# A change to a kernel

A Trainium2 kernel in Tile for eight cores. Each change is traced through the code before it is run; then its result is given, and at the end why.

## The inputs

From the reference program:

~~~python
kernel_name = 'mk_early_fusion_d1_tok_img768_r4_19c204'
~~~

The reference program's inputs, by name, type and shape, before any split over the cores:

~~~text
x: bfloat16 [16, 3, 96, 96]
txt: bfloat16 [16, 77, 192]
L0_tok_proj_w: bfloat16 [192, 768]
L0_tok_proj_b: bfloat16 [192]
L0_attn_w_qkv: bfloat16 [192, 576]
L0_attn_b_qkv: bfloat16 [576]
L0_attn_scale: bfloat16 [12]
L0_attn_w_proj: bfloat16 [192, 192]
L0_attn_b_proj: bfloat16 [192]
L0_ffn_posembed: bfloat16 [16, 192]
L0_ffn_pos_w: bfloat16 [192, 192]
L0_ffn_pos_b: bfloat16 [192]
L0_ffn_gate_w: bfloat16 [192, 192]
L0_ffn_gate_b: bfloat16 [192]
L0_ffn_eg_w: bfloat16 [16, 96, 192]
L0_ffn_eu_w: bfloat16 [16, 96, 192]
L0_ffn_ed_w: bfloat16 [16, 192, 192]
L0_ffn_sg_w: bfloat16 [192, 384]
L0_ffn_su_w: bfloat16 [192, 384]
L0_ffn_sd_w: bfloat16 [384, 192]
L0_ffn_ln_g: bfloat16 [192]
L0_ffn_ln_b: bfloat16 [192]
L0_ffn_m1_w: bfloat16 [192, 192]
L0_ffn_m1_b: bfloat16 [192]
L0_ffn_m2_w: bfloat16 [192, 192]
L0_ffn_m2_b: bfloat16 [192]
~~~

## The kernel

This version passes the check below. Parts that the changes do not touch are left out, as marked.

~~~python
import concourse.bass as bass
from concourse import mybir
A = mybir.AluOpType
F = mybir.ActivationFunctionType
X = mybir.AxisListType.X
f32 = mybir.dt.float32
bf = mybir.dt.bfloat16
h16 = mybir.dt.float16
i32 = mybir.dt.int32
PSUM = bass.MemoryType.PSUM
# ... lines 11 to 19 stand in the diff
    steps = []
    p = 1
    while p < n:
        k = p
        while k >= 1:
            comps = []
            for j in range(k % p, n - k, 2 * k):
                for i in range(k):
                    a, b = i + j, i + j + k
                    g = a // (2 * p)
                    if g == b // (2 * p) and b < real and g * 2 * p + p < real:
                        comps.append((a, b))
            steps.append((k, comps))
            k //= 2
        p *= 2
    need = set(range(keep))
    out = []
    for k, c in reversed(steps):
        cc = [(a, b, a in need, b in need) for a, b in c if a in need or b in need]
        for a, b, _, _ in cc:
# ... lines 40 to 43 left out
def patterns(idx):
    idx = sorted(idx)
    runs = []
    for x in idx:
        if runs and runs[-1][0] + runs[-1][1] == x:
            runs[-1][1] += 1
        else:
            runs.append([x, 1])
    res = []
    i = 0
    while i < len(runs):
        s, l = runs[i]
        st, c = 0, 1
        if i + 1 < len(runs) and runs[i + 1][1] == l:
            st = runs[i + 1][0] - s
            c = 2
            while i + c < len(runs) and runs[i + c][1] == l and runs[i + c][0] - runs[i + c - 1][0] == st:
                c += 1
        res.append([s, st, c, l])
        i += c
    out = []
    i = 0
    while i < len(res):
        s, st, c, l = res[i]
        m, big = 1, 0
        while i + m < len(res) and res[i + m][1:] == [st, c, l] and (m == 1 or res[i + m][0] - res[i + m - 1][0] == big):
            if m == 1:
                big = res[i + 1][0] - s
            m += 1
        out.append((s, big, m, st, c, l))
        i += m
    return out
def wire_ap(base, pat, shift, T):
    s, big, m, st, c, l = pat
    dims = [list(base.ap[0])]
    if m > 1:
        dims.append([big * T, m])
    if c > 1:
        dims.append([st * T, c])
    dims.append([1, l * T])
    return bass.AP(tensor=base.tensor, offset=base.offset + (s + shift) * T, ap=dims)
def lin_ap(base, pat, start, T):
    s, big, m, st, c, l = pat
    dims = [list(base.ap[0])]
    if m > 1:
        dims.append([c * l * T, m])
    if c > 1:
        dims.append([l * T, c])
    dims.append([1, l * T])
# ... lines 93 to 98 stand in the diff
    ins = {k: v[tuple(slice(None) for _ in v.shape)] for k, v in ins.items()}
    V, S, G, PE = nc.vector, nc.scalar, nc.gpsimd, nc.tensor
    g = lambda n: ins["L0_ffn_" + n]
    at = lambda n: ins["L0_attn_" + n]
    out = outs[0][:, :, :]
    es = contextlib.ExitStack()
    with es:
        es.enter_context(nc.allow_low_precision(reason="fp16 activations"))
        cp = es.enter_context(tc.tile_pool(name="const", bufs=1))
        wk = es.enter_context(tc.tile_pool(name="work", bufs=2))
        def kload(name, ap, nf, bias=None, eng=nc.sync):
            t = cp.tile([97 if bias is not None else 96, 2, nf], bf, name=name)
            eng.dma_start(out=t[0:96], in_=ap.rearrange("(c k) n -> k c n", k=96))
            if bias is not None:
                eng.dma_start(out=t[96:97, 1, :], in_=bias.unsqueeze(0))
            return t
        xim = [cp.tile([48, 6, 96], bf, name=f"xim{b}") for b in range(2)]
        txt = [cp.tile([77, 192], bf, name=f"txt{b}") for b in range(2)]
        pw = cp.tile([96, 2, 768], bf, name="pw")
# ... lines 118 to 131 left out
        gw = kload("gw", g("gate_w"), 192)
        gb = cp.tile([1, 192], bf, name="gb")
        nc.sync.dma_start(out=gb[:], in_=g("gate_b").unsqueeze(0))
        wp = kload("wp", at("w_proj"), 192, at("b_proj"))
        big = cp.tile([128, 384], bf, name="big")
        G.memset(big[:], 0.0)
        G.affine_select(out=big[:, :], in_=big[:, :], compare_op=A.not_equal, fill=1.0, base=128, pattern=[[-1, 384]], channel_multiplier=1)
        ident = big[:, 128:256]
        id96 = big[0:96, 128:224]
        shiftm = big[0:77, 128 - 36:128 - 36 + NT]
        idh = cp.tile([128, 128], h16, name="idh")
        G.tensor_copy(out=idh[:], in_=ident)
        nidh = cp.tile([128, 128], h16, name="nidh")
        G.tensor_scalar(out=nidh[:], in0=ident, scalar1=-1.0, scalar2=1.0, op0=A.mult, op1=A.mult)
        id4 = cp.tile([NT, 4, NT], bf, name="id4")
        G.tensor_copy(out=id4[:], in_=big[0:NT, 128:128 + NT].unsqueeze(1).broadcast_to([NT, 4, NT]))
        maskd = cp.tile([NT, NT], bf, name="maskd")
        G.memset(maskd[:], 0.0)
        G.affine_select(out=maskd[:], in_=maskd[:], compare_op=A.not_equal, fill=-1e30, base=0, pattern=[[-1, NT]], channel_multiplier=1)
        G.memset(maskd[0:1, 0:1], 0.0)
        ones = cp.tile([NT, NT], h16, name="ones")
        G.memset(ones[:], 1.0)
        ind = cp.tile([1, NT], bf, name="ind")
        G.memset(ind[:], 0.0)
        G.memset(ind[:, 0:36], 1.0)
        mhalf = cp.tile([128, 1], f32, name="mhalf")
        G.memset(mhalf[:], -0.5)
        hm = cp.tile([96, 2, 6], f32, name="hm")
        G.memset(hm[:], 1.0)
        G.affine_select(out=hm[:], in_=hm[:], compare_op=A.is_ge, fill=0.0, base=0, pattern=[[0, 2], [-16, 6]], channel_multiplier=1)
        G.affine_select(out=hm[:], in_=hm[:], compare_op=A.is_ge, fill=0.0, base=15, pattern=[[0, 2], [16, 6]], channel_multiplier=-1)
        qm = cp.tile([96, 2, 6], f32, name="qm")
# ... lines 164 to 190 stand in the diff
        pwT = cp.tile([48, 16, 192], bf, name="pwT")
        for q in range(4):
            ps = PS([48, 4, 2, 96], bf, "pst")
            for k in range(4):
                for c in range(2):
                    PE.transpose(ps[:, k, c, :], pw[:, c, :].rearrange("e (k w) -> e k w", w=16)[:, :, 4 * q + k], id96)
            dst = pwT[:, 4 * q:4 * q + 4, :].rearrange("k a n -> k (a n)")
            src = ps[:].rearrange("k a c n -> k (a c n)")
            if q % 2:
                S.copy(out=dst, in_=src)
            else:
                V.tensor_copy(out=dst, in_=src)
        def gate_prep():
            pT = wk.tile([97, 2, 16], bf, name="pT")
            G.memset(pT[96:97], 1.0)
            ps = PS([96, 2, 16], bf, "psp")
            for c in range(2):
                PE.transpose(ps[:, c, :], pose[:, 96 * c:96 * c + 96], big[0:16, 128:144])
            V.tensor_copy(out=pT[0:96], in_=ps[:])
            pl = PS([16, 192], f32, "pl")
            PE.matmul(pl[:], lhsT=pT[0:96, 0, :], rhs=posw[0:96, 0, :], start=True, stop=False)
            PE.matmul(pl[:], lhsT=pT[:, 1, :], rhs=posw[:, 1, :], start=False, stop=True)
            mx = wk.tile([16, 1], f32, name="pmx")
            V.tensor_reduce(out=mx[:], in_=pl[:], axis=X, op=A.max, negate=True)
            pe = wk.tile([16, 192], f32, name="pe")
            sm = wk.tile([16, 1], f32, name="psm")
            S.activation(out=pe[:], in_=pl[:], func=F.Exp, bias=mx[:], accum_out=sm[:])
            V.reciprocal(out=sm[:], in_=sm[:])
            V.tensor_scalar_mul(out=pe[:], in0=pe[:], scalar1=sm[:])
            pst = PS([96, 2, 16], f32, "pst2")
            for c in range(2):
                PE.transpose(pst[:, c, :], pe[:, 96 * c:96 * c + 96], id32[0:16, 0:16])
            peT = cp.tile([96, 2, 16], f32, name="peT")
            V.tensor_copy(out=peT[:], in_=pst[:])
            vv = wk.tile([96, 2], f32, name="vvs")
            sq = wk.tile([96, 2, 192], f32, name="gsq")
            for c in range(2):
                S.activation(out=sq[:, c, :], in_=gw[:, c, :], func=F.Square, accum_out=vv[:, c:c + 1])
            p2 = wk.tile([96, 2, 16], f32, name="p2")
            V.tensor_tensor(out=p2[:], in0=peT[:], in1=peT[:], op=A.mult)
            bsq = wk.tile([1, 192], f32, name="bsq")
            bv = wk.tile([1, 1], f32, name="bv")
            S.activation(out=bsq[:], in_=gb[:], func=F.Square, accum_out=bv[:])
            pv = PS([1, 16], f32, "pv")
            for c in range(2):
                PE.matmul(pv[:], lhsT=vv[:, c:c + 1], rhs=p2[:, c, :], start=(c == 0), stop=(c == 1))
            ce = wk.tile([1, 16], f32, name="ce")
            V.tensor_scalar(out=ce[:], in0=pv[:], scalar1=bv[:], scalar2=0.81 / 192, op0=A.add, op1=A.mult)
            half = wk.tile([1, 16], f32, name="half")
            G.memset(half[:], 0.5)
            G.tensor_tensor(out=ce[:], in0=ce[:], in1=half[:], op=A.pow)
            brow = wk.tile([1, 16, 192], f32, name="brow")
            V.tensor_tensor(out=brow[:], in0=gb[:].unsqueeze(1).broadcast_to([1, 16, 192]), in1=ce[:].unsqueeze(2).broadcast_to([1, 16, 192]), op=A.subtract)
            we = cp.tile([97, 2, 16, 192], f32, name="we")
            nc.sync.dma_start(out=we[96:97, 1], in_=brow[:])
# ... lines 246 to 252 stand in the diff
                PE.transpose(ps[:, c, 0:NT], src[:, 96 * c:96 * c + 96], idt[0:NT, 0:NT])
            return ps[:, :, 0:NT]
        def attention(b):
            hp = PS([NT, 192], f32, "hp")
            PE.matmul(hp[:], lhsT=shiftm, rhs=txt[b][:], start=True, stop=False)
            for w in range(16):
                PE.matmul(hp[0:36, :], lhsT=xim[b][:].rearrange("p n (m w) -> p n m w", w=16)[:, :, :, w], rhs=pwT[:, w, :], start=False, stop=False)
            PE.matmul(hp[:], lhsT=ind[:], rhs=pb[:], start=False, stop=True)
            h = wk.tile([NT, 192], f32, name="h")
            S.copy(out=h[:], in_=hp[:])
            xn = wk.tile([NT, 192], h16, name="xn")
            layernorm(h[:], xn[:], 1e-5)
            xt = xnT[b]
            S.copy(out=xt[0:96], in_=transpose2(xn, h16, idh))
            yield
            qk = PS([96, 4, NT], f32, "qk")
            for i in (2, 3, 0, 1):
                PE.matmul(qk[:, i, :], lhsT=wq[0:96, 0, 96 * i:96 * i + 96], rhs=xt[0:96, 0, :], start=True, stop=False)
# ... lines 271 to 279 left out
            vp = PS([NT, 192], f32, "vp")
# ... lines 281 to 300 left out
            for bk in range(3):
                st = PS([NT, 4, NT], f32, "st")
                PE.matmul(st[:], lhsT=maskd[:], rhs=id4[:], start=True, stop=False)
                p = 0
                for c, h0, h1 in HS[bk]:
                    PE.matmul(st[:, p:p + h1 - h0, :], lhsT=qks[:, 2 + c, :], rhs=qe[:, c, h0:h1, :], start=False, stop=False)
                    p += h1 - h0
                PE.matmul(st[:], lhsT=ones[:], rhs=dgs[bk][:], start=False, stop=True)
                S.activation(out=PT[:, 4 * bk:4 * bk + 4, :], in_=st[:], func=F.Exp)
            o = PS([NT, 12, 17], f32, "o")
            for hh in range(12):
                PE.matmul(o[:, hh, :], lhsT=PT[:, hh, :], rhs=vaug[b][:, hh, :], start=True, stop=True)
            yield
            rd = wk.tile([NT, 12], f32, name="rd")
            V.reciprocal(out=rd[:], in_=o[:, :, 16])
            on = wk.tile([NT, 12, 16], h16, name="on")
            V.tensor_tensor(out=on[:], in0=o[:, :, 0:16], in1=rd[:].unsqueeze(2).broadcast_to([NT, 12, 16]), op=A.mult)
            S.copy(out=oT[b][0:96], in_=transpose2(on[:].rearrange("t h d -> t (h d)"), h16, idh))
# ... lines 319 to 340 stand in the diff
        nc.sync.dma_start(out=sdw[:], in_=g("sd_w").rearrange("(c k) n -> k c n", k=128))
        egu = cp.tile([96, 2, NE, 192], bf, name="egu")
        nc.sync.dma_start(out=egu[:, 0], in_=g("eg_w").rearrange("e k n -> k e n"))
        nc.sync.dma_start(out=egu[:, 1], in_=g("eu_w").rearrange("e k n -> k e n"))
        edw = cp.tile([96, NE, 2, 192], bf, name="edw")
        for c in range(2):
            nc.sync.dma_start(out=edw[:, :, c, :], in_=g("ed_w")[:, 96 * c:96 * c + 96, :].rearrange("e k n -> k e n"))
        m1 = kload("m1", g("m1_w"), 192)
        m2 = kload("m2", g("m2_w"), 192, g("m2_b"))
        cols = cp.tile([96, 3, 2], f32, name="cols")
        cols16 = cp.tile([96, 3, 2], bf, name="cols16")
# ... lines 352 to 557 stand in the diff
~~~

## The check

Each version is built for the chip and then run in the instruction-level simulator with its race detector on. The run must end, and the outputs must be finite and agree with the reference within bounds. A version can fail by a data race, a semaphore race, a deadlock, NaN or inf, wrong values, a read of memory that it has not written, or a refusal by the build. The simulator fills memory that was never written with NaN and refuses most reads of bytes that still belong to an earlier tile. Tile gives a tile its slot at its first write; tiles of one tag take their slots in the order in which the code first writes them, while other ready work may be reordered; a deadlock over slots is found when the kernel is built.

## Change 1, to the kernel above

~~~diff
--- before.py
+++ after.py
@@ -11,9 +11,12 @@
 NT = 113
 NE = 16
 ALL = ("core_a", "core_b", "hbm")
-STREAMS = [("P", 5), ("E", 7), ("D", 4)]
-f32r = mybir.dt.float32r
-EVEN = 96
+STREAMS = [("P", [("A", e) for e in range(0, 4)]), ("P", [("A", e) for e in range(4, 8)]), ("P", [("A", e) for e in range(8, 12)]),
+           ("E", [("A", e) for e in range(12, 16)]), ("E", [("B", e) for e in range(0, 4)]),
+           ("D", [("B", e) for e in range(4, 8)]), ("D", [("C", e) for e in range(0, 4)] + [("Z", 0)])]
+PEC = 0.83
+LAT = 100
+ETYPES = {"V": mybir.EngineType.DVE, "G": mybir.EngineType.Pool, "S": mybir.EngineType.Activation, "T": mybir.EngineType.PE}
 def input_shard_spec():
     return {"x": (ALL, None, None, None), "txt": (ALL, None, None)}
 def sort_steps(real=192, n=256, keep=96):
@@ -93,6 +96,95 @@
     return bass.AP(tensor=base.tensor, offset=base.offset + start * T, ap=dims)
 def pat_len(pat):
     return pat[2] * pat[4] * pat[5]
+class Plan:
+    def __init__(self, res):
+        self.ops = []
+        self.res = res
+    def add(self, eng, n, deps, fn, acq=None, rel=None, fixed=0):
+        c = {"V": 1.0417, "G": 2.156, "S": 0.833, "T": PEC}[eng] * n + {"V": 65, "G": 52, "S": 95, "T": 12}[eng] + fixed
+        self.ops.append((eng, c, [d for d in deps if d is not None], fn, acq, rel))
+        return len(self.ops) - 1
+    def order(self):
+        import heapq
+        ops = self.ops
+        n = len(ops)
+        succ = [[] for _ in range(n)]
+        indeg = [0] * n
+        for i, o in enumerate(ops):
+            for d in set(o[2]):
+                succ[d].append(i)
+                indeg[i] += 1
+        cp = [0] * n
+        for i in range(n - 1, -1, -1):
+            cp[i] = ops[i][1] + LAT + max([cp[j] for j in succ[i]], default=0)
+        free_at = dict.fromkeys("VGST", 0)
+        ready = {e: [] for e in "VGST"}
+        res = dict(self.res)
+        for i in range(n):
+            if indeg[i] == 0:
+                heapq.heappush(ready[ops[i][0]], (-cp[i], i))
+        ev, seq, now, done = [], [], 0, 0
+        while done < n:
+            for e in "VGST":
+                if free_at[e] <= now and ready[e]:
+                    held, pick = [], None
+                    while ready[e]:
+                        c = heapq.heappop(ready[e])
+                        a = ops[c[1]][4]
+                        if a and res[a] == 0:
+                            held.append(c)
+                            continue
+                        pick = c[1]
+                        break
+                    for h in held:
+                        heapq.heappush(ready[e], h)
+                    if pick is not None:
+                        if ops[pick][4]:
+                            res[ops[pick][4]] -= 1
+                        free_at[e] = now + ops[pick][1]
+                        seq.append(pick)
+                        heapq.heappush(ev, (free_at[e], 0, pick))
+            assert ev, "deadlock"
+            now, kind, i = heapq.heappop(ev)
+            if kind == 0:
+                done += 1
+                if ops[i][5]:
+                    res[ops[i][5]] += 1
+                heapq.heappush(ev, (now + LAT, 1, i))
+            else:
+                for j in succ[i]:
+                    indeg[j] -= 1
+                    if indeg[j] == 0:
+                        heapq.heappush(ready[ops[j][0]], (-cp[j], j))
+        return seq
+    def emit(self):
+        for i in self.order():
+            self.ops[i][3]()
+def chunks(idx, n):
+    res = []
+    for s0, bg, m, st, c, l in patterns(idx):
+        if m * c == 1:
+            for o in range(0, l, n):
+                res.append((s0 + o, 0, 1, 0, 1, min(n, l - o)))
+            continue
+        per = max(1, n // l)
+        if m > 1 and c <= per:
+            k = max(1, per // c)
+            for o in range(0, m, k):
+                res.append((s0 + o * bg, bg, min(k, m - o), st, c, l))
+        else:
+            for i in range(m):
+                for o in range(0, c, per):
+                    res.append((s0 + i * bg + o * st, 0, 1, st, min(per, c - o), l))
+    return res
+def flat_like(t, n, dst):
+    base = t[:, 0:n]
+    dims = [list(base.ap[0])]
+    stride = n
+    for d in list(dst.shape)[1:]:
+        stride //= d
+        dims.append([stride, d])
+    return bass.AP(tensor=base.tensor, offset=base.offset, ap=dims)
 def kernel(tc, ins, outs):
     import contextlib
     nc = tc.nc
@@ -164,27 +256,30 @@
         V.tensor_tensor(out=qm[:], in0=hm[:], in1=scl[:].rearrange("p (c h) -> p c h", c=2), op=A.mult)
         id32 = cp.tile([128, 128], f32, name="id32")
         G.tensor_copy(out=id32[:], in_=ident)
-        h2 = [cp.tile([NT, 192], f32, name=f"h2_{b}") for b in range(2)]
-        zTh = [cp.tile([96, 2, NT], h16, name=f"zTh{b}") for b in range(2)]
+        zero = cp.tile([1, 384], bf, name="zero")
+        G.memset(zero[:], 0.0)
+        h2 = [cp.tile([128, 192], f32, name=f"h2_{b}") for b in range(2)]
+        zTh = cp.tile([96, 2, 226], h16, name="zTh")
+        zT = cp.tile([97, 2, 226], f32, name="zT")
         vaug = [cp.tile([NT, 12, 17], h16, name=f"vaug{b}") for b in range(2)]
         xnT = [cp.tile([97, 2, NT], h16, name=f"xnT{b}") for b in range(2)]
         oT = [cp.tile([97, 2, NT], h16, name=f"oT{b}") for b in range(2)]
-        zT = [cp.tile([97, 2, NT], f32, name=f"zT{b}") for b in range(2)]
         for b in range(2):
             G.memset(vaug[b][:], 1.0)
             G.memset(xnT[b][96:97], 1.0)
             G.memset(oT[b][96:97], 1.0)
-            G.memset(zT[b][96:97].bitcast(f32), 1.0)
+        G.memset(zT[96:97], 1.0)
         def layernorm(src, dst, eps):
-            st = wk.tile([NT, 6], f32, name="bst")
-            mv = wk.tile([NT, 2], f32, name="bmv")
-            V.bn_stats(out=st[:], in_=src)
-            V.bn_aggr(out=mv[:], in_=st[:])
-            ve = wk.tile([NT, 1], f32, name="bve")
-            V.tensor_scalar_add(out=ve[:], in0=mv[:, 1:2], scalar1=eps)
-            rs = wk.tile([NT, 1], f32, name="brs")
-            G.tensor_tensor(out=rs[:], in0=ve[:], in1=mhalf[0:NT, :], op=A.pow)
-            V.tensor_scalar(out=dst, in0=src, scalar1=mv[:, 0:1], scalar2=rs[:], op0=A.subtract, op1=A.mult)
+            R = src.shape[0]
+            st = wk.tile([128, 6], f32, name="bst")[0:R]
+            mv = wk.tile([128, 2], f32, name="bmv")[0:R]
+            V.bn_stats(out=st, in_=src)
+            V.bn_aggr(out=mv, in_=st)
+            ve = wk.tile([128, 1], f32, name="bve")[0:R]
+            V.tensor_scalar_add(out=ve, in0=mv[:, 1:2], scalar1=eps)
+            rs = wk.tile([128, 1], f32, name="brs")[0:R]
+            G.tensor_tensor(out=rs, in0=ve, in1=mhalf[0:R, :], op=A.pow)
+            V.tensor_scalar(out=dst, in0=src, scalar1=mv[:, 0:1], scalar2=rs, op0=A.subtract, op1=A.mult)
         pa_cm = tc.tile_pool(name="psA", bufs=8, space=PSUM)
         pa = pa_cm.__enter__()
         PS = lambda shape, dt, name: pa.tile(shape, dt, name=name, tag="w")
@@ -246,7 +341,7 @@
             for e in range(16):
                 for c in range(2):
                     G.tensor_scalar(out=we[0:96, c, e, :], in0=gw[:, c, :], scalar1=peT[:, c, e:e + 1], scalar2=1.0, op0=A.mult, op1=A.mult)
-            return we
+            return we, peT
         def transpose2(src, dt, idt):
             ps = PS([96, 2, 128], dt, "ptr")
             for c in range(2):
@@ -319,22 +414,21 @@
             pp = PS([NT, 192], f32, "pp")
             PE.matmul(pp[:], lhsT=oT[b][0:96, 0, :], rhs=wp[0:96, 0, :], start=True, stop=False)
             PE.matmul(pp[:], lhsT=oT[b][:, 1, :], rhs=wp[:, 1, :], start=False, stop=True)
-            V.tensor_tensor(out=h2[b][:], in0=pp[:], in1=h[:], op=A.add)
+            V.tensor_tensor(out=h2[b][0:NT], in0=pp[:], in1=h[:], op=A.add)
             yield
             z = wk.tile([NT, 192], f32, name="z")
-            layernorm(h2[b][:], z[:], 1e-5)
+            layernorm(h2[b][0:NT], z[:], 1e-5)
             tr = transpose2(z, f32, id32)
-            S.copy(out=zT[b][0:96], in_=tr)
-            V.tensor_copy(out=zTh[b][:], in_=tr)
-            yield z
+            S.copy(out=zT[0:96, :, NT * b:NT * b + NT], in_=tr)
+            V.tensor_copy(out=zTh[:, :, NT * b:NT * b + NT], in_=tr)
+            yield
         gens = [attention(0), attention(1)]
-        zs = [None, None]
-        we = None
+        we = peT = None
         for stage in range(6):
             for b in range(2):
-                zs[b] = next(gens[b])
+                next(gens[b])
             if stage == 0:
-                we = gate_prep()
+                we, peT = gate_prep()
         sgw = kload("sgw", g("sg_w"), 384)
         suw = kload("suw", g("su_w"), 384)
         sdw = cp.tile([128, 3, 192], bf, name="sdw")
@@ -352,206 +446,284 @@
         for i, n in enumerate(("ln_g", "ln_b", "m1_b")):
             nc.sync.dma_start(out=cols16[:, i, :], in_=g(n).rearrange("(c k) -> k c", k=96))
         G.tensor_copy(out=cols[:], in_=cols16[:])
+        gwf = cp.tile([97, 2, 192], f32, name="gwf")
+        G.tensor_copy(out=gwf[0:96], in_=gw[:])
+        gb32 = cp.tile([1, 192], f32, name="gb32")
+        G.tensor_copy(out=gb32[:], in_=gb[:])
+        nc.sync.dma_start(out=gwf[96:97, 1, :], in_=gb32[:])
+        h2r = [h2[0], cp.tile([128, 192], f32, name="h2B")]
+        nc.sync.dma_start(out=h2r[0][NT:128, :], in_=h2[1][0:15, :])
+        nc.sync.dma_start(out=h2r[1][0:98, :], in_=h2[1][15:NT, :])
+        xz = cp.tile([97, 2, 16, 2], f32, name="xz")
+        G.memset(xz[96:97], 1.0)
+        for c in range(2):
+            G.tensor_tensor(out=xz[0:96, c], in0=peT[:, c, :].unsqueeze(2).broadcast_to([96, 16, 2]), in1=zT[0:96, c, 224:226].unsqueeze(1).broadcast_to([96, 16, 2]), op=A.mult)
+        zrow = {k: cp.tile([128, 192], h16, name="zrow" + k) for k in "ABC"}
+        zrow["Z"] = cp.tile([32, 192], h16, name="zrowZ")
+        zz = cp.tile([96, 2, 16, 2], h16, name="zz")
+        G.tensor_copy(out=zz[:], in_=zTh[:, :, 224:226].unsqueeze(2).broadcast_to([96, 2, 16, 2]))
+        for kind in "ABCZ":
+            ps = PS([128, 192], f32, "zrp")
+            for c in range(2):
+                dst = lambda p0, p1: ps[p0:p1, 96 * c:96 * c + 96]
+                if kind == "A":
+                    PE.matmul(dst(0, 128), lhsT=zTh[:, c, 0:128], rhs=idh[0:96, 0:96], start=True, stop=True)
+                elif kind == "B":
+                    for i in range(2):
+                        PE.matmul(dst(64 * i, 64 * i + 64), lhsT=zTh[:, c, 128:192], rhs=idh[0:96, 0:96], start=True, stop=True)
+                elif kind == "C":
+                    for i in range(4):
+                        PE.matmul(dst(32 * i, 32 * i + 32), lhsT=zTh[:, c, 192:224], rhs=idh[0:96, 0:96], start=True, stop=True)
+                else:
+                    PE.matmul(dst(0, 32), lhsT=zz[:, c].rearrange("p e t -> p (e t)"), rhs=idh[0:96, 0:96], start=True, stop=True)
+            (S.copy if kind in "AC" else V.tensor_copy)(out=zrow[kind][:], in_=ps[0:32] if kind == "Z" else ps[:])
         streams = []
+        for si, (kind, colz) in enumerate(STREAMS):
+            T = len(colz)
+            D = cp.tile([128, 192, T], f32, name=f"D{si}")
+            tmp = cp.tile([128, 96, T], f32, name=f"tmp{si}") if kind != "E" else None
+            D16 = D[:].rearrange("p w t -> p (w t)").bitcast(h16).rearrange("p (w t two) -> p w t two", t=T, two=2)
+            streams.append(dict(kind=kind, T=T, cols=colz, D=D, D16=D16, tmp=tmp, i=si))
         nk = 0
-        for b in range(2):
-            e0 = 0
-            for kind, T in STREAMS:
-                si = len(streams)
-                D = cp.tile([NT, 192, T], f32, name=f"D{si}")
-                tmp = cp.tile([NT, 96, T], f32, name=f"tmp{si}") if kind != "E" else None
-                D16 = D[:].rearrange("p w t -> p (w t)").bitcast(h16).rearrange("p (w t two) -> p w t two", t=T, two=2)
-                streams.append(dict(kind=kind, T=T, b=b, e0=e0, D=D, D16=D16, tmp=tmp, i=si))
-                e0 += T
-        for j in range(len(STREAMS)):
-            for b in range(2):
-                s = streams[b * len(STREAMS) + j]
-                T, e0, D16 = s["T"], s["e0"], s["D16"]
-                G.tensor_copy(out=D16[:, :, :, 0], in_=zs[b][:].unsqueeze(2).broadcast_to([NT, 192, T]))
-                for c in range(0, T, 2):
-                    n = min(2, T - c)
-                    e = e0 + c
-                    kp = PS([NT, 2, 192], f32, "kp")
-                    PE.matmul(kp[:, 0:n, :], lhsT=zT[b][0:96, 0, :], rhs=we[0:96, 0, e:e + n, :], start=True, stop=False)
-                    PE.matmul(kp[:, 0:n, :], lhsT=zT[b][:, 1, :], rhs=we[:, 1, e:e + n, :], start=False, stop=True)
-                    dst = D16[:, :, c:c + n, 1].rearrange("p w t -> p t w")
-                    if nk % 2:
-                        V.tensor_copy(out=dst, in_=kp[:, 0:n, :])
+        for s in streams:
+            T, D16 = s["T"], s["D16"]
+            c = 0
+            while c < T:
+                kind, e = s["cols"][c]
+                n = 1
+                while c + n < T and s["cols"][c + n] == (kind, e + n):
+                    n += 1
+                if kind == "Z":
+                    G.memset(s["D"][32:128, :, c:c + n], 0.0) if False else None
+                    for p0 in (32, 64, 96):
+                        G.memset(s["D"][p0:p0 + 32, :, c:c + n], 0.0)
+                R = 32 if kind == "Z" else 128
+                G.tensor_copy(out=D16[0:R, :, c:c + n, 0], in_=zrow[kind][:].unsqueeze(2).broadcast_to([R, 192, n]))
+                for j in range(0, n, 2):
+                    m = min(2, n - j)
+                    kp = PS([128, 2, 192], f32, "kp")
+                    if kind == "Z":
+                        for k in range(2):
+                            PE.matmul(kp[0:32, 0, :], lhsT=xz[0:96 + k, k].rearrange("p e t -> p (e t)"), rhs=gwf[0:96 + k, k, :], start=(k == 0), stop=(k == 1))
                     else:
-                        S.copy(out=dst, in_=kp[:, 0:n, :])
+                        G_ = {"A": 1, "B": 2, "C": 4}[kind]
+                        W_ = 128 // G_
+                        t0 = {"A": 0, "B": 128, "C": 192}[kind]
+                        for i in range(G_):
+                            for k in range(2):
+                                ee = e + j + (16 // G_) * i
+                                PE.matmul(kp[W_ * i:W_ * i + W_, 0:m, :], lhsT=zT[0:96 + k, k, t0:t0 + W_], rhs=we[0:96 + k, k, ee:ee + m, :], start=(k == 0), stop=(k == 1))
+                    dst = D16[0:R, :, c + j:c + j + m, 1].rearrange("p w t -> p t w")
+                    (V.tensor_copy if nk % 2 else S.copy)(out=dst, in_=kp[0:R, 0:m, :])
                     nk += 1
+                c += n
         pa_cm.__exit__(None, None, None)
         pe_ = es.enter_context(tc.tile_pool(name="psE", bufs=4, space=PSUM, reuse_waits="tile"))
         yps = es.enter_context(tc.tile_pool(name="psY", bufs=1, space=PSUM, reuse_waits="tile"))
         pw_ = es.enter_context(tc.tile_pool(name="psW", bufs=3, space=PSUM, reuse_waits="tile"))
         PW = lambda shape, dt, name: pw_.tile(shape, dt, name=name, tag="w")
-        def hv(ap):
-            a = [list(d) for d in ap.ap]
-            return ap.bitcast(h16)
-        def chunk_idx(idx, n):
-            pt = patterns(idx)
-            res = []
-            for p in pt:
-                s0, bg, m, st, c, l = p
-                if l >= n:
-                    for o in range(0, l, n):
-                        assert m * c == 1 or l <= n
-                    if m * c == 1:
-                        for o in range(0, l, n):
-                            res.append([(s0 + o, 0, 1, 0, 1, min(n, l - o))])
-                        continue
-                runs = [s0 + i * bg + j * st for i in range(m) for j in range(c)]
-                per = max(1, n // l)
-                if m > 1 and c <= per:
-                    k = max(1, per // c)
-                    for o in range(0, m, k):
-                        res.append([(s0 + o * bg, bg, min(k, m - o), st, c, l)])
-                else:
-                    for i in range(m):
-                        for o in range(0, c, per):
-                            res.append([(s0 + i * bg + o * st, 0, 1, st, min(per, c - o), l)])
-            return [q for r in res for q in r]
-        def step(s, comps, k):
+        plan = Plan({"E": 4, "W": 3, "X": 3})
+        hv = lambda ap: ap.bitcast(h16)
+        def step(s, comps, k, prev):
             T = s["T"]
             base = s["D"][:].rearrange("p w t -> p (w t)")
             both_idx = [a for a, _, x, y in comps if x and y]
             both = patterns(both_idx)
             oa = patterns([a for a, _, x, y in comps if x and not y])
             ob = patterns([a for a, _, x, y in comps if y and not x])
-            pos = 0
+            cur = []
             if s["kind"] == "E":
                 pend = []
-                for pt in chunk_idx(both_idx, 256 // T):
+                for pt in chunks(both_idx, 256 // T):
                     n = pat_len(pt) * T * 2
-                    ps = pe_.tile([NT, 512], f32, name="eps", tag="e")
-                    PE.matmul(ps[:, 0:n], lhsT=idh[0:NT, 0:NT], rhs=hv(wire_ap(base, pt, 0, T)), start=True, stop=False)
-                    PE.matmul(ps[:, 0:n], lhsT=idh[0:NT, 0:NT], rhs=hv(wire_ap(base, pt, k, T)), start=False, stop=False)
-                    pend.append((pt, n, ps))
+                    box = {}
+                    def mm1(pt=pt, n=n, box=box):
+                        box["ps"] = ps = pe_.tile([128, 512], f32, name="eps", tag="e")
+                        PE.matmul(ps[:, 0:n], lhsT=idh[:], rhs=hv(wire_ap(base, pt, 0, T)), start=True, stop=False)
+                        PE.matmul(ps[:, 0:n], lhsT=idh[:], rhs=hv(wire_ap(base, pt, k, T)), start=False, stop=False)
+                    pend.append((pt, n, box, plan.add("T", 2 * n, prev, mm1, acq="E")))
+                mids = []
                 for pt in both:
-                    a, b2 = wire_ap(base, pt, 0, T), wire_ap(base, pt, k, T)
-                    V.tensor_tensor(out=a, in0=a, in1=b2, op=A.max)
-                for pt, n, ps in pend:
-                    PE.matmul(ps[:, 0:n], lhsT=nidh[0:NT, 0:NT], rhs=hv(wire_ap(base, pt, 0, T)), start=False, stop=True)
-                    dst = hv(wire_ap(base, pt, k, T))
-                    S.copy(out=dst, in_=flat_like(ps, n, dst))
+                    def mx(pt=pt):
+                        a, b2 = wire_ap(base, pt, 0, T), wire_ap(base, pt, k, T)
+                        V.tensor_tensor(out=a, in0=a, in1=b2, op=A.max)
+                    mids.append(plan.add("V", pat_len(pt) * T, prev + [p[3] for p in pend], mx))
+                for pt, n, box, p in pend:
+                    def mm2(pt=pt, n=n, box=box):
+                        PE.matmul(box["ps"][:, 0:n], lhsT=nidh[:], rhs=hv(wire_ap(base, pt, 0, T)), start=False, stop=True)
+                    def ev(pt=pt, n=n, box=box):
+                        dst = hv(wire_ap(base, pt, k, T))
+                        S.copy(out=dst, in_=flat_like(box["ps"], n, dst))
+                    q = plan.add("T", n, mids + [p], mm2)
+                    cur.append(plan.add("S", n, [q], ev, rel="E"))
             else:
                 tb = s["tmp"][:].rearrange("p w t -> p (w t)")
+                pos = 0
                 for pt in both:
                     a, b2, t = wire_ap(base, pt, 0, T), wire_ap(base, pt, k, T), lin_ap(tb, pt, pos, T)
+                    n = pat_len(pt) * T
                     pos += pat_len(pt)
+                    mx = lambda o, a=a, b2=b2, op=A.max: V.tensor_tensor(out=o, in0=a, in1=b2, op=op)
                     if s["kind"] == "P":
-                        G.tensor_tensor(out=t.bitcast(i32), in0=a.bitcast(i32), in1=b2.bitcast(i32), op=A.add)
-                        V.tensor_tensor(out=a, in0=a, in1=b2, op=A.max)
-                        G.tensor_tensor(out=b2.bitcast(i32), in0=t.bitcast(i32), in1=a.bitcast(i32), op=A.subtract)
+                        x = plan.add("G", n, prev, lambda a=a, b2=b2, t=t: G.tensor_tensor(out=t.bitcast(i32), in0=a.bitcast(i32), in1=b2.bitcast(i32), op=A.add))
+                        y = plan.add("V", n, prev + [x], lambda mx=mx, a=a: mx(a))
+                        cur.append(plan.add("G", n, [y], lambda a=a, b2=b2, t=t: G.tensor_tensor(out=b2.bitcast(i32), in0=t.bitcast(i32), in1=a.bitcast(i32), op=A.subtract)))
                     else:
-                        V.tensor_tensor(out=t, in0=a, in1=b2, op=A.max)
-                        V.tensor_tensor(out=b2, in0=a, in1=b2, op=A.min)
-                        S.copy(out=a, in_=t)
-            for pt in oa:
-                a, b2 = wire_ap(base, pt, 0, T), wire_ap(base, pt, k, T)
-                V.tensor_tensor(out=a, in0=a, in1=b2, op=A.max)
-            for pt in ob:
-                a, b2 = wire_ap(base, pt, 0, T), wire_ap(base, pt, k, T)
-                V.tensor_tensor(out=b2, in0=a, in1=b2, op=A.min)
-        def flat_like(ps, n, dst):
-            base = ps[:, 0:n]
-            shp = list(dst.shape)[1:]
-            dims = [list(base.ap[0])]
-            stride = n
-            for d in shp:
-                stride //= d
-                dims.append([stride, d])
-            return bass.AP(tensor=base.tensor, offset=base.offset, ap=dims)
-        zero = cp.tile([1, 384], bf, name="zero")
-        G.memset(zero[:], 0.0)
-        Y = yps.tile([NT, 2, 192], f32, name="Y")
-        def ymm(b, lhsT, rhs):
-            PE.matmul(Y[:, b, :], lhsT=lhsT, rhs=rhs, start=False, stop=False, skip_group_check=True)
+                        x = plan.add("V", n, prev, lambda mx=mx, t=t: mx(t))
+                        y = plan.add("V", n, prev + [x], lambda mx=mx, b2=b2: mx(b2, op=A.min))
+                        cur += [y, plan.add("S", n, [x, y], lambda a=a, t=t: S.copy(out=a, in_=t))]
+            for pts, sh, op in ((oa, 0, A.max), (ob, k, A.min)):
+                for pt in pts:
+                    def one(pt=pt, sh=sh, op=op):
+                        V.tensor_tensor(out=wire_ap(base, pt, sh, T), in0=wire_ap(base, pt, 0, T), in1=wire_ap(base, pt, k, T), op=op)
+                    cur.append(plan.add("V", pat_len(pt) * T, prev, one))
+            return cur
+        Y = yps.tile([128, 2, 192], f32, name="Y")
+        vTA = cp.tile([96, 16, 128], bf, name="vTA")
+        vTB = cp.tile([96, 16, 98], bf, name="vTB")
+        def ymm(part, lhsT, rhs):
+            PE.matmul(Y[0:128 if part == 0 else 98, part, :], lhsT=lhsT, rhs=rhs, start=False, stop=False, skip_group_check=True)
         def yflat(start, stop):
-            PE.matmul(Y[:].rearrange("t b n -> t (b n)"), lhsT=zero[:, 0:NT], rhs=zero[:], start=start, stop=stop, skip_group_check=True)
-        def shared():
-            yflat(True, False)
-            for b in range(2):
-                sl = wk.tile([128, 3, NT], f32, name="sl")
-                hid = wk.tile([128, 3, NT], h16, name="shid")
-                gp = PW([128, 3, NT], f32, "sgp")
-                up = PW([128, 3, NT], f32, "sup")
-                for t, w in ((gp, sgw), (up, suw)):
+            PE.matmul(Y[:].rearrange("t b n -> t (b n)"), lhsT=zero[:, 0:128], rhs=zero[:], start=start, stop=stop, skip_group_check=True)
+        PARTS = ((0, 128), (128, 98))
+        yops = []
+        y0 = plan.add("T", 384, [], lambda: yflat(True, False))
+        def shared(part):
+            t0, n = PARTS[part]
+            bx = {}
+            def up_mm(key, w):
+                def f():
+                    t = bx[key] = PW([128, 3, 128], f32, "s" + key)
                     for i in range(3):
                         for c in range(2):
-                            PE.matmul(t[:, i, :], lhsT=w[:, c, 128 * i:128 * i + 128], rhs=zTh[b][:, c, :], start=(c == 0), stop=(c == 1))
-                S.activation(out=sl[:], in_=gp[:], func=F.Silu)
-                V.tensor_tensor(out=hid[:], in0=up[:], in1=sl[:], op=A.mult)
+                            PE.matmul(t[:, i, 0:n], lhsT=w[:, c, 128 * i:128 * i + 128], rhs=zTh[:, c, t0:t0 + n], start=(c == 0), stop=(c == 1))
+                return f
+            def silu():
+                bx["sl"] = wk.tile([128, 3, 128], f32, name="sl")
+                S.activation(out=bx["sl"][:, :, 0:n], in_=bx["g"][:, :, 0:n], func=F.Silu)
+            def mul():
+                bx["h"] = wk.tile([128, 3, 128], h16, name="shid")
+                V.tensor_tensor(out=bx["h"][:, :, 0:n], in0=bx["u"][:, :, 0:n], in1=bx["sl"][:, :, 0:n], op=A.mult)
+            def dn():
                 for i in range(3):
-                    ymm(b, hid[:, i, :], sdw[:, i, :])
-        def post1(s):
-            b, T, K, si = s["b"], s["T"], s["D16"], s["i"]
-            vv = wk.tile([NT, T, 96], bf, name="vv")
-            ex = wk.tile([NT, T, 96], f32, name="ex")
-            sm = wk.tile([NT, T], f32, name="sm")
-            nm = wk.tile([NT, T], f32, name="nm")
-            V.tensor_scalar_mul(out=nm[:], in0=K[:, 0, :, 1], scalar1=-1.0)
+                    ymm(part, bx["h"][:, i, 0:n], sdw[:, i, :])
+            a = plan.add("T", 6 * n, [], up_mm("g", sgw), acq="W")
+            b = plan.add("T", 6 * n, [a], up_mm("u", suw), acq="W")
+            c = plan.add("S", 3 * n, [a], silu, rel="W")
+            d = plan.add("V", 3 * n, [b, c], mul, rel="W", fixed=60)
+            yops.append(plan.add("T", 3 * 192, [d, y0], dn))
+        def post1(s, prev):
+            T, K = s["T"], s["D16"]
+            bx = {}
+            def neg():
+                bx["vv"] = wk.tile([128, T, 96], bf, name="vv")
+                bx["ex"] = wk.tile([128, T, 96], f32, name="ex")
+                bx["sm"] = wk.tile([128, T], f32, name="sm")
+                bx["nm"] = wk.tile([128, T], f32, name="nm")
+                V.tensor_scalar_mul(out=bx["nm"][:], in0=K[:, 0, :, 1], scalar1=-1.0)
+            a = plan.add("V", T, prev, neg)
+            es_ = []
             for c in range(T):
-                S.activation(out=ex[:, c, :], in_=K[:, 0:96, c, 1], func=F.Exp, bias=nm[:, c:c + 1], accum_out=sm[:, c:c + 1])
-            V.reciprocal(out=sm[:], in_=sm[:])
-            for c in range(T):
-                V.scalar_tensor_tensor(out=vv[:, c, :], in0=ex[:, c, :], scalar=sm[:, c:c + 1], in1=K[:, 0:96, c, 0], op0=A.mult, op1=A.mult)
-            vp = PW([96, T, 128], bf, "vp")
-            for c in range(T):
-                PE.transpose(vp[:, c, 0:NT], vv[:, c, :], big[0:NT, 128:128 + NT])
-            vT = cp.tile([96, T, NT], bf, name=f"vT{si}")
-            S.copy(out=vT[:], in_=vp[:, :, 0:NT])
-            s["vT"] = vT
-        def post2(s):
-            b, T = s["b"], s["T"]
-            for c in range(T):
-                e = s["e0"] + c
-                gu = PW([96, 4, NT], f32, "gu")
+                es_.append(plan.add("S", 96, [a], lambda c=c: S.activation(out=bx["ex"][:, c, :], in_=K[:, 0:96, c, 1], func=F.Exp, bias=bx["nm"][:, c:c + 1], accum_out=bx["sm"][:, c:c + 1]), fixed=190))
+            r = plan.add("V", 8 * T, es_, lambda: V.reciprocal(out=bx["sm"][:], in_=bx["sm"][:]))
+            ms = [plan.add("V", 96, [r], lambda c=c: V.scalar_tensor_tensor(out=bx["vv"][:, c, :], in0=bx["ex"][:, c, :], scalar=bx["sm"][:, c:c + 1], in1=K[:, 0:96, c, 0], op0=A.mult, op1=A.mult)) for c in range(T)]
+            def tr():
+                bx["vp"] = vp = PW([96, T, 128], bf, "vp")
+                for c in range(T):
+                    PE.transpose(vp[:, c, :], bx["vv"][:, c, :], ident)
+            t = plan.add("T", 128 * T, ms, tr, acq="W")
+            c = 0
+            groups = []
+            while c < T:
+                kind, e = s["cols"][c]
+                n = 1
+                while c + n < T and s["cols"][c + n] == (kind, e + n):
+                    n += 1
+                groups.append((kind, e, c, n))
+                c += n
+            for gi, (kind, e, c, n) in enumerate(groups):
+                def ev(kind=kind, e=e, c=c, n=n):
+                    vp = bx["vp"]
+                    if kind == "A":
+                        S.copy(out=vTA[:, e:e + n, :], in_=vp[:, c:c + n, :])
+                    elif kind in "BC":
+                        q, w, t0 = (2, 64, 0) if kind == "B" else (4, 32, 64)
+                        for i in range(q):
+                            ee = e + i * (16 // q)
+                            S.copy(out=vTB[:, ee:ee + n, t0:t0 + w], in_=vp[:, c:c + n, w * i:w * i + w])
+                    else:
+                        S.copy(out=vTB[:, :, 96:98], in_=vp[:, c, 0:32].rearrange("p (e t) -> p e t", t=2))
+                o = plan.add("S", 128 * n, [t], ev, rel="W" if gi == len(groups) - 1 else None, fixed=0 if kind in "AZ" else 200)
+                for i in range(n):
+                    done.setdefault((kind, e + i), o)
+        done = {}
+        def post2(part, e):
+            n = PARTS[part][1]
+            src = vTA if part == 0 else vTB
+            deps = [done["A", e]] if part == 0 else [done["B", e % 8], done["C", e % 4], done["Z", 0]]
+            bx = {}
+            def up():
+                bx["gu"] = gu = PW([96, 4, 128], f32, "gu")
                 for i in range(4):
-                    PE.matmul(gu[:, i, :], lhsT=egu[:, i // 2, e, 96 * (i % 2):96 * (i % 2) + 96], rhs=s["vT"][:, c, :], start=True, stop=True)
-                sl = wk.tile([96, 2, NT], f32, name="esl")
-                S.activation(out=sl[:], in_=gu[:, 0:2, :], func=F.Silu)
-                hid = wk.tile([96, 2, NT], bf, name="ehid")
-                V.tensor_tensor(out=hid[:], in0=gu[:, 2:4, :], in1=sl[:], op=A.mult)
+                    PE.matmul(gu[:, i, 0:n], lhsT=egu[:, i // 2, e, 96 * (i % 2):96 * (i % 2) + 96], rhs=src[:, e, :], start=True, stop=True)
+            def silu():
+                bx["sl"] = wk.tile([96, 2, 128], f32, name="esl")
+                S.activation(out=bx["sl"][:, :, 0:n], in_=bx["gu"][:, 0:2, 0:n], func=F.Silu)
+            def mul():
+                bx["h"] = wk.tile([96, 2, 128], bf, name="ehid")
+                V.tensor_tensor(out=bx["h"][:, :, 0:n], in0=bx["gu"][:, 2:4, 0:n], in1=bx["sl"][:, :, 0:n], op=A.mult)
+            def dn():
                 for i in range(2):
-                    ymm(b, hid[:, i, :], edw[:, e, i, :])
-        order = [streams[b * len(STREAMS) + j] for j in range(len(STREAMS)) for b in range(2)]
+                    ymm(part, bx["h"][:, i, 0:n], edw[:, e, i, :])
+            a = plan.add("T", 4 * n, deps, up, acq="W")
+            b = plan.add("S", 2 * n, [a, silu_gate], silu)
+            c = plan.add("V", 2 * n, [b], mul, rel="W", fixed=60)
+            yops.append(plan.add("T", 2 * 192, [c, y0], dn))
         SS = sort_steps()
-        for s in order:
+        for s in streams:
+            prev = []
             for k, comps in SS:
-                step(s, comps, k)
-            post1(s)
-        shared()
-        for s in order:
-            post2(s)
-        yflat(False, True)
-        fin = cp.tile([NT, 2, 192], bf, name="fin")
-        for b in range(2):
-            yn = wk.tile([NT, 192], h16, name="yn")
-            layernorm(Y[:, b, :], yn[:], 1e-6)
+                prev = step(s, comps, k, prev)
+            post1(s, prev)
+        silu_gate = plan.add("T", 1, list(set(done.values())), lambda: None)
+        for part in range(2):
+            shared(part)
+        for part in range(2):
+            for e in range(NE):
+                post2(part, e)
+        plan.add("T", 384, yops, lambda: yflat(False, True))
+        with tc.manual_schedule(engines=set(ETYPES.values())):
+            plan.emit()
+        fin = [cp.tile([128, 192], bf, name=f"fin{p}") for p in range(2)]
+        for p in range(2):
+            n = PARTS[p][1]
+            yn = wk.tile([128, 192], h16, name="yn")
+            layernorm(Y[0:n, p, :], yn[0:n], 1e-6)
             ps = PW([96, 2, 128], h16, "ptr2")
             for c in range(2):
-                PE.transpose(ps[:, c, 0:NT], yn[:, 96 * c:96 * c + 96], idh[0:NT, 0:NT])
-            ynT = wk.tile([96, 2, NT], h16, name="ynT")
-            aT = wk.tile([97, 2, NT], h16, name="aT")
+                PE.transpose(ps[:, c, 0:n], yn[0:n, 96 * c:96 * c + 96], idh[0:n, 0:n])
+            ynT = wk.tile([96, 2, 128], h16, name="ynT")
+            aT = wk.tile([97, 2, 128], h16, name="aT")
             G.memset(aT[96:97], 1.0)
             for c in range(2):
-                S.activation(out=ynT[:, c, :], in_=ps[:, c, 0:NT], func=F.Identity, scale=cols[:, 0, c:c + 1], bias=cols[:, 1, c:c + 1])
-            ap_ = PW([96, 2, NT], f32, "aps")
+                S.activation(out=ynT[:, c, 0:n], in_=ps[:, c, 0:n], func=F.Identity, scale=cols[:, 0, c:c + 1], bias=cols[:, 1, c:c + 1])
+            ap_ = PW([96, 2, 128], f32, "aps")
             for i in range(2):
                 for c in range(2):
-                    PE.matmul(ap_[:, i, :], lhsT=m1[:, c, 96 * i:96 * i + 96], rhs=ynT[:, c, :], start=(c == 0), stop=(c == 1))
-                S.activation(out=aT[0:96, i, :], in_=ap_[:, i, :], func=F.Silu, bias=cols[:, 2, i:i + 1])
-            op = PW([NT, 192], f32, "op")
-            PE.matmul(op[:], lhsT=aT[0:96, 0, :], rhs=m2[0:96, 0, :], start=True, stop=False)
-            PE.matmul(op[:], lhsT=aT[:, 1, :], rhs=m2[:, 1, :], start=False, stop=True)
-            V.tensor_tensor(out=fin[:, b, :], in0=op[:], in1=h2[b][:], op=A.add)
-        every = cp.tile([NT, 8, 384], bf, name="every")
+                    PE.matmul(ap_[:, i, 0:n], lhsT=m1[:, c, 96 * i:96 * i + 96], rhs=ynT[:, c, 0:n], start=(c == 0), stop=(c == 1))
+                S.activation(out=aT[0:96, i, 0:n], in_=ap_[:, i, 0:n], func=F.Silu, bias=cols[:, 2, i:i + 1])
+            op = PW([128, 192], f32, "op")
+            PE.matmul(op[0:n], lhsT=aT[0:96, 0, 0:n], rhs=m2[0:96, 0, :], start=True, stop=False)
+            PE.matmul(op[0:n], lhsT=aT[:, 1, 0:n], rhs=m2[:, 1, :], start=False, stop=True)
+            V.tensor_tensor(out=fin[p][0:n], in0=op[0:n], in1=h2r[p][0:n], op=A.add)
+        G.memset(fin[1][96:128, :], 0.0) if False else None
+        every = cp.tile([128, 8, 2, 192], bf, name="every")
         with tc.collective(replica_groups=[list(range(8))], shared_outs=[every[:]], sems=1) as cc:
             (recv,) = cc.sems
-            cc.remote_dma_broadcast_einops(every[:], fin[:].rearrange("p b d -> p (b d)"), remote_sem=recv, repeat="R p f -> S p R f")
-            cc.wait_inc(recv, 16, acquire=[every[:]])
-        ov = out.rearrange("(r i) t d -> t r i d", i=2)
-        ev = every[:].rearrange("p r (i d) -> p r i d", i=2)
-        nc.sync.dma_start(out=ov[0:112], in_=ev[0:112])
-        nc.scalar.dma_start(out=ov[112:113], in_=ev[112:113])
+            cc.remote_dma_broadcast_einops(every[:, :, 0, :], fin[0][:], remote_sem=recv, repeat="R p f -> S p R f")
+            cc.remote_dma_broadcast_einops(every[0:98, :, 1, :], fin[1][0:98, :], remote_sem=recv, repeat="R p f -> S p R f")
+            cc.wait_inc(recv, 32, acquire=[every[:]])
+        of = out.flatten_outer_dims().rearrange("(r t) d -> t r d", r=8)
+        nc.sync.dma_start(out=of[0:128], in_=every[:, :, 0, :])
+        nc.scalar.dma_start(out=of[128:224], in_=every[0:96, :, 1, :])
+        nc.sync.dma_start(out=of[224:226], in_=every[96:98, :, 1, :])
~~~

### Trace

1. Hunks in order.
 - Constants: `STREAMS` becomes seven lists of (kind, expert): T = 4,4,4,4,4,4,5. Kinds are P for streams 0-2, E for 3-4, D for 5-6. `PEC`, `LAT`, `ETYPES` are new.
 - `Plan`, `chunks`, `flat_like`: a list scheduler over V, G, S, T with counted resources.
 - Constant tiles: `zero` moved, `h2` 128 rows, merged `zT`/`zTh` of 226 columns, `layernorm` by rows.
 - `gate_prep` also returns `peT`; the attention tail writes column slices.
 - `gwf`, `h2r`, `xz`, `zrow`, and the keys loop with packed output partitions.
 - Sort, post1, shared and post2 become plan ops; `vTA`, `vTB` are new; emission is under `manual_schedule`.
 - Tail: two `fin` tiles, two broadcasts, wait 32, three output DMAs.

2. Packed columns. Kind A uses tokens 0-127, B 128-191 in two halves, C 192-223 in four quarters, Z tokens 224-225 for 16 experts in 32 rows. For stream 4 (B, e = 0..3), half i reads `ee = e + j + 8*i`: experts 0-3 and 8-11. Stream 5 gives 4-7 and 12-15. C gives e, e+4, e+8, e+12. The evacuations use the same `e + i * (16 // q)`. Every expert is covered once, so the deps `done["B", e % 8]` and `done["C", e % 4]` name the right producers.

3. Who writes the new operands? `zT[96:97]` is set to 1.0 and rows 0-95 come from both batches (0-112, 113-225). `xz[96:97]` is 1.0. `gwf[96:97, 1, :]` comes by DMA from `gb32`; `gwf` slot c=0 row 96 is unwritten, but k=0 reads `gwf[0:96 + k, k, :]`, rows 0-95. In D6, Z rows 32-127 are zeroed and rows 0-31 written, so the full-partition sort reads written bytes. Closed.

4. Engines and memory. `psE` 4, `psY` 1, `psW` 3 make eight banks. `vp` at T=5 is 5*128*2 = 1280 bytes; `Y` is 1536 bytes; `eps` is 2048. Matmul outputs start at partitions 0, 32, 64, 96, which the Trainium skill lists as the column-tile starts. G ops in the sort touch only SBUF. No refusal appears here.

5. Plan resources: `Plan({"E": 4, "W": 3, "X": 3})`. "X" is never acquired. W counts `psW` slots: taken by `tr`, `up_mm`, `up`; freed by `ev`, `silu`, `mul`. No resource counts the `wk` tiles, which have `bufs=2`: `nm`, `ex`, `sm`, `vv`, `sl`, `shid`, `esl`, `ehid`. Question: can the emitted per-engine order need three live tiles of a two-slot tag?

6. Take post2. `up` (T, acq W), `silu` (S, deps `[a, silu_gate]`), `mul` (V, rel W, first write of `ehid`), `dn` (T, last read of `ehid`). Costs for n=128:
 - up: 512*0.83+12 = 437
 - silu: 256*0.833+95 = 308
 - mul: 256*1.0417+125 = 392
 - dn: 384*0.83+12 = 331
 `up` precedes its own `dn`, so its critical path is longer; the heap takes a ready `up` before a `dn` whenever W > 0.

7. Run the planner from the gate's opening, three ups (u0, u1, u2) already holding W. Time 0 is the start of silu 0.
 - silu 0-308, 308-616, 616-925.
 - mul0 408-800, mul1 800-1191, mul2 1191-1583.
 - W freed at 800: u3 runs 800-1237. dn0 is ready only at 900.
 - At 1237 W has been free since 1191: u4 runs 1237-1674, ahead of dn0.
 - At 1674 W has been free since 1583: u5 runs 1674-2110, again ahead.
 - u3's mul3 ends near 2137, so at 2110 W is 0 and dn0 goes.
 The T order is u3, u4, u5, dn0.

8. Replay on real slots. mul0 and mul1 take both `ehid` slots. mul2 first-writes a third `ehid`; it needs the slot read by dn0 or dn1. Both stand on the TensorE queue behind u5. u5 is the sixth `gu`; with three slots in `psW`, mul0 and mul1 released the ones u3 and u4 took, so u5 needs the slot mul2 releases. Cycle: mul2 waits for dn0, dn0 is behind u5, u5 waits for mul2. The skill says MATMULs start and complete in program order, so dn0 cannot overtake. `manual_schedule` names all four engines; its body is left out, but its purpose is to keep the emitted order, and the plan depends on that.

9. Does the cycle depend on the assumed start? With fewer gus prefilled the steady rates still matter: W returns about every 392-446 ns against 437 per `up`, so `dn` waits behind several ups. With n=98 in part 1, costs are up 337, silu 258, mul 329 and dn 331, and the pattern is similar. The exact position may shift, but ups preferred with three gu slots against two `ehid` slots make it likely.

10. A second place: W held across `silu_gate`. `up` is not gated, only `silu` is, and `silu_gate` depends on `list(set(done.values()))`, hence on every `tr`, each needing W. If stream 3 (kind E, experts 12-15) finishes early, ups 12, 13, 14 take all three W while P streams still sort. Their `mul` waits on the gate; the gate waits on `tr` of streams 0-2, which cannot acquire. `assert ev, "deadlock"` then fires while planning. Does it happen? G carries two passes at 2.156 ns for three P streams, about 5.2 us for a full 96-pair step (3*2*880 ns), while TensorE carries about 3.8 us for the two E streams. E streams tend to finish earlier. If all streams finish within a few microseconds, higher-priority `tr` ops could win W, so this place is likely rather than certain.

11. A third place: `ex` has two slots and is first written by `exp` on S. Its release is `ms` on V, which ranks below remaining sort ops. S may place a third stream's `exp` before an E-stream evacuation that a V op ahead of `ms` needs. That is another possible cycle.

12. Tail. Two broadcasts each account for 16 and `cc.wait_inc(recv, 32, ...)` matches. Output rows 0-127, 128-223 and 224-225 cover 226. `every[98:128, :, 1]` is unread. The `if False` lines emit the memset nowhere: `G.memset(...) if False else None` evaluates to None. Closed.

13. Ranking. The earliest is the planner's own assertion (step 10); if it is survived, the slot cycle over `ehid` and `gu` (step 8) is met when slots are assigned at build. Both are the same kind: waits that never end. No refusal or wrong index was found ahead of them. The forecast is a deadlock found at build.

Verdict before the run: it deadlocks (chance of passing: 10 in 100).

### Result

The version deadlocked.

~~~text
concourse.bass_interp.DeadlockException: Deadlock detected!
Tile ex_2252 (needed by I-2266, InstActivation from kernel.py::627) is waiting for a slot of tag 'ex' (without tag= or offset=, a tile's tag is its name) of pool 'work' (bufs=2); all of that tag's slots are held by ex_2186, ex_2191.
Tile sm_2253 (needed by I-2266, InstActivation from kernel.py::627) is waiting for a slot of tag 'sm' (without tag= or offset=, a tile's tag is its name) of pool 'work' (bufs=2); all of that tag's slots are held by sm_2187, sm_2192.
Tile nm_2263 (needed by I-2264, InstTensorScalarPtr from kernel.py::623) is waiting for a slot of tag 'nm' (without tag= or offset=, a tile's tag is its name) of pool 'work' (bufs=2); all of that tag's slots are held by nm_2200, nm_2254.
If the tiles on a line above must be live at the same time, raise bufs= for their tag or give some of them another tag.
Core 0, ins I-2265, InstTensorScalarPtr from kernel.py::629 deadlocked waiting for instruction I-2264, InstTensorScalarPtr from kernel.py::623 to start in instruction I-2265
Core 0, ins I-2267, InstReciprocal from kernel.py::628 deadlocked waiting for instruction I-2265, InstTensorScalarPtr from kernel.py::629 to start in instruction I-2267
Core 0, ins I-2272, InstMatmult from kernel.py::633 deadlocked waiting for instruction I-2265, InstTensorScalarPtr from kernel.py::629 to complete in instruction I-2272
Core 0, ins I-2277, InstTensorScalarPtr from kernel.py::623 deadlocked waiting for instruction I-2267, InstReciprocal from kernel.py::628 to start in instruction I-2277
Core 0, ins I-2277, InstTensorScalarPtr from kernel.py::623 deadlocked waiting for instruction I-2264, InstTensorScalarPtr from kernel.py::623 to start in instruction I-2277
Core 0, ins I-2278, InstActivation from kernel.py::627 deadlocked waiting for instruction I-2266, InstActivation from kernel.py::627 to start in instruction I-2278
[cut]
~~~

## Why change 1 failed

Another version passed the same check. Against the failing version (the hunks that bear on the fault; 5 others are left out):

~~~diff
--- before.py
+++ after.py
@@ -522,7 +522,8 @@
         yps = es.enter_context(tc.tile_pool(name="psY", bufs=1, space=PSUM, reuse_waits="tile"))
         pw_ = es.enter_context(tc.tile_pool(name="psW", bufs=3, space=PSUM, reuse_waits="tile"))
         PW = lambda shape, dt, name: pw_.tile(shape, dt, name=name, tag="w")
-        plan = Plan({"E": 4, "W": 3, "X": 3})
+        hw = es.enter_context(tc.tile_pool(name="hid", bufs=4))
+        plan = Plan({"E": 4, "W": 3, "H": 4, "J": 2})
         hv = lambda ap: ap.bitcast(h16)
         def step(s, comps, k, prev):
             T = s["T"]
@@ -611,15 +612,13 @@
             b = plan.add("T", 6 * n, [a], up_mm("u", suw), acq="W")
             c = plan.add("S", 3 * n, [a], silu, rel="W")
             d = plan.add("V", 3 * n, [b, c], mul, rel="W", fixed=60)
-            yops.append(plan.add("T", 3 * 192, [d, y0], dn))
+            yops.append(plan.add("T", 3 * 192, [d, y0], dn, boost=3000))
         def post1(s, prev):
             T, K = s["T"], s["D16"]
             bx = {}
             def neg():
-                bx["vv"] = wk.tile([128, T, 96], bf, name="vv")
-                bx["ex"] = wk.tile([128, T, 96], f32, name="ex")
-                bx["sm"] = wk.tile([128, T], f32, name="sm")
-                bx["nm"] = wk.tile([128, T], f32, name="nm")
+                for nm, sh, dt in (("vv", [128, T, 96], bf), ("ex", [128, T, 96], h16), ("sm", [128, T], f32), ("nm", [128, T], f32)):
+                    bx[nm] = cp.tile(sh, dt, name=f"{nm}{s['i']}")
                 V.tensor_scalar_mul(out=bx["nm"][:], in0=K[:, 0, :, 1], scalar1=-1.0)
             a = plan.add("V", T, prev, neg)
             es_ = []
@@ -667,18 +666,18 @@
                 for i in range(4):
                     PE.matmul(gu[:, i, 0:n], lhsT=egu[:, i // 2, e, 96 * (i % 2):96 * (i % 2) + 96], rhs=src[:, e, :], start=True, stop=True)
             def silu():
-                bx["sl"] = wk.tile([96, 2, 128], f32, name="esl")
+                bx["sl"] = hw.tile([96, 2, 128], f32, name="esl")
                 S.activation(out=bx["sl"][:, :, 0:n], in_=bx["gu"][:, 0:2, 0:n], func=F.Silu)
             def mul():
-                bx["h"] = wk.tile([96, 2, 128], bf, name="ehid")
+                bx["h"] = hw.tile([96, 2, 128], bf, name="ehid")
                 V.tensor_tensor(out=bx["h"][:, :, 0:n], in0=bx["gu"][:, 2:4, 0:n], in1=bx["sl"][:, :, 0:n], op=A.mult)
             def dn():
                 for i in range(2):
                     ymm(part, bx["h"][:, i, 0:n], edw[:, e, i, :])
             a = plan.add("T", 4 * n, deps, up, acq="W")
-            b = plan.add("S", 2 * n, [a, silu_gate], silu)
+            b = plan.add("S", 2 * n, [a, silu_gate], silu, acq="H")
             c = plan.add("V", 2 * n, [b], mul, rel="W", fixed=60)
-            yops.append(plan.add("T", 2 * 192, [c, y0], dn))
+            yops.append(plan.add("T", 2 * 192, [c, y0], dn, rel="H", boost=3000))
         SS = sort_steps()
         for s in streams:
             prev = []
~~~

`neg` in `post1` takes `vv`, `ex`, `sm` and `nm` from `wk`, a pool of `bufs=2`, for seven streams, while `Plan({"E": 4, "W": 3, "X": 3})` counts only PSUM slots. The planner therefore interleaves more than two streams, and the message shows the engines held to the emitted order: I-2265 waits for I-2264 to start.

The message shows the cycle. On VectorE, I-2264 (`neg`) wants `nm_2263`; its two slots are held by `nm_2200` and `nm_2254`. `nm_2254` is freed by its stream's `Exp` ops. I-2266 is one, since `ex_2252`, `sm_2253` and `nm_2254` are numbered in the order in which one `neg` makes them. It cannot start because `ex_2252` finds its slots held by `ex_2186` and `ex_2191`, and `sm_2253` finds its slots held by `sm_2187` and `sm_2192`. An `ex` slot is freed by the `scalar_tensor_tensor` ops; I-2265 is one, likely of a holding stream, and it waits for I-2264 to start. What keeps `nm_2200` is not printed; likely its `Exp` ops queue behind I-2266.

The deciding rule comes from the code and the message: a fixed issue order must not put a first write that needs a slot ahead of the op that leads to that slot's release on the same engine.

The repair gives each stream its own tiles, `bx[nm] = cp.tile(sh, dt, name=f"{nm}{s['i']}")`. With no shared tag there is no slot wait, so this cures the cycle; `ex` also becomes `h16`.

On a chip. The build stops while the instructions are being ordered, so no program exists and nothing reaches a chip.

The trace in hindsight. Right outcome, mostly by another cause: step 13 ranks two other places first. Step 5 found the root, uncounted `wk` tiles, and step 11 came nearest with `ex`.

Step 13, "The earliest is the planner's own assertion": false; planning ended and instructions were emitted, so step 10's stall did not occur.
Step 13, "the slot cycle over `ehid` and `gu`": the slots reported are `ex`, `sm` and `nm`.
Step 11, "an E-stream evacuation that a V op ahead of `ms` needs": the op ahead is `neg`, waiting for an `nm` slot.

The sums in step 7 recount correctly. Step 10's "about 5.2 us" is a slip: 3*2*880 ns is about 5.3 us, and nothing turns on it. The cycle of step 8 is not reached in this version; the passing one counts it with `acq="H"`, `rel="H"` and four `hid` slots. Step 10's ungated `up` remains there, and that plan completes. Step 8 leaned on `manual_schedule`, whose body is not printed.

To carry over. When a change fixes engine order with its own list scheduler, compare every rotating tile tag used in the planned ops, SBUF as well as PSUM, with the resources the planner counts. For each uncounted tag, count how many streams can be live at once against `bufs`.
